# A change to a kernel

A Trainium2 kernel in raw Bass. Each change is traced through the code before it is run; then its result is given, and at the end why.

## The inputs

The reference program's inputs, by name, type and shape:

~~~text
x: float32 [64, 128, 160]
ctx_2048: float32 [64, 77, 256]
fside_S_0: float32 [128]
L0_xattn_a1_wq: float32 [160, 1280]
L0_xattn_a1_wk: float32 [160, 1280]
L0_xattn_a1_wv: float32 [160, 1280]
L0_xattn_a1_wo: float32 [1280, 160]
L0_xattn_a1_bo: float32 [160]
L0_xattn_a2_wq: float32 [160, 1280]
L0_xattn_a2_wk: float32 [256, 1280]
L0_xattn_a2_wv: float32 [256, 1280]
L0_xattn_a2_wo: float32 [1280, 160]
L0_xattn_a2_bo: float32 [160]
L0_xattn_ff_w1: float32 [160, 1280]
L0_xattn_ff_b1: float32 [1280]
L0_xattn_ff_w2: float32 [640, 160]
L0_xattn_ff_b2: float32 [160]
L0_xattn_ln1_g: float32 [160]
L0_xattn_ln1_b: float32 [160]
L0_xattn_ln2_g: float32 [160]
L0_xattn_ln2_b: float32 [160]
L0_xattn_ln3_g: float32 [160]
L0_xattn_ln3_b: float32 [160]
L1_xattn_W_q: float32 [160, 160]
L1_xattn_W_k: float32 [256, 160]
L1_xattn_W_v: float32 [256, 160]
L1_xattn_W_k_ip: float32 [256, 160]
L1_xattn_W_v_ip: float32 [256, 160]
L1_xattn_W_out: float32 [160, 160]
L1_xattn_b_out: float32 [160]
~~~

## The kernel

This version passes the check below. Parts that the changes do not touch are left out, as marked.

~~~python
import concourse.bass as bass
from concourse import mybir
from contextlib import ExitStack
def xattn_program(nc: bass.Bass, D, out: bass.AP):
    fp32 = mybir.dt.float32
    f32r = mybir.dt.float32r
    ALU = mybir.AluOpType
    ACT = mybir.ActivationFunctionType
    AX = mybir.AxisListType.X
    x_dram, ctx_dram = D["x"], D["ctx_2048"]
    B, N, C = x_dram.shape
    T, E = ctx_dram.shape[1:]
    H, DH = 20, 64
    INNER = H * DH
    FF = 4 * C
    GB = 4
    GROUPS = B // GB
    NP = H // 2
    HB = GB // 2
    HT = HB * 128
    U0 = NP * 2
    M = C - 128
    NIP = 4
    TT = T - NIP
    TS = T + NIP + 1
    D1 = C // H
    GS = TT + NIP + 1
    GV = GS + 2 * D1
# ... lines 29 to 33 left out
    NL0 = 2 * U0
    F = FF // 128
    L1_SLOT = [0, 1, 2, 3, 5, 7, 9, 11, 13, 15, 18, 21, 24, 27, 30, 33, 38, 41, 44, 47]
    FIRST, LAST = -1, 73
    UNIT = {}
    for s in range(60):
        UNIT[s] = NL0 + L1_SLOT.index(s) if s in L1_SLOT else s - sum(x < s for x in L1_SLOT)
    SLOT = {n: s for s, n in UNIT.items()}
    NORM_SLOT = {(0, 0): 1, (0, 1): 8, (1, 0): SLOT[9] + 7, (1, 1): SLOT[19] + 7, (2, 0): SLOT[29] + 7,
                 (3, 0): 63, (2, 1): SLOT[39] + 7, (3, 1): 70}
    NORMS = list(NORM_SLOT)
    REAL_NORMS = [kh for kh in NORMS if kh[0] < 3]
    FF_SLOT = [58, 59, 60, 61, 62] + [68, 68, 68, 69, 69]
    DOWN_SLOT = [63, 70]
    Q1_SLOT = [65, 72]
    PREP_SLOT = [24, 28]
    VIP_SLOT = 62
    K1_SLOT = {0: 71, 1: 15}
    CTX1_SLOT = {0: 64, 1: 65, 2: 14, 3: 23}
    TAIL_SLOT = [SLOT[NL0 + W1 * b + W1 - 1] + 5 for b in range(GB)]
    ctx = ExitStack()
    with ctx:
        def sb(name, shape, dt=fp32):
            return ctx.enter_context(nc.sbuf_tensor(name, shape, dt))
        def split_weights(name, n):
            return (sb(name + "_hi", [128, n], f32r), sb(name + "_lo", [128, n], f32r),
                    sb(name + "_rem", [128, n], f32r))
# ... lines 61 to 67 left out
        w_2 = sb("w_2", [128, FF // 128, C])
# ... lines 69 to 71 left out
        w_kip = sb("w_kip", [128, 2, C])
        w_vip = sb("w_vip", [128, 2, C])
        w_out = sb("w_out", [128, C])
        w_out_rem = sb("w_out_rem", [128, C])
        ln_g = sb("ln_g", [128, 3, C])
        ln_b = sb("ln_b", [128, 3, C])
        bias = sb("bias", [128, 4, C])
        b_1 = sb("b_1", [128, 2 * FF // 128])
        fside = sb("fside", [128, 1])
        ident = sb("ident", [128, 128])
        is_ip = sb("is_ip", [TS, 1])
        not_ip = sb("not_ip", [TS, 1])
        head_of_row = sb("head_of_row", [128, 4])
        own_head = sb("own_head", [H * NIP, H, D1])
        pick = sb("pick", [GB * NIP, GB, H * NIP])
        p_half = sb("p_half", [128, H])
        p_mhalf = sb("p_mhalf", [128, GB])
        xres = sb("xres", [128, GB, C])
        x1 = sb("x1", [128, GB, C])
        cin = sb("cin", [TS, HB, E])
        cT = sb("cT", [128, 2, 2, GB * TS], f32r)
        cipT = sb("cipT", [128, 2, GB * NIP])
        cst = sb("cst", [TS, 4, HB])
# ... lines 95 to 101 left out
        qk = sb("qk", [128, 2, 3, HT])
        v_sb = sb("v_sb", [128, 2, HB, 4, DH + 1])
        SE = sb("SE", [128, 3, 512])
        PTs = sb("PTs", [128, 2, 512])
        work = sb("work", [128, 1024])
        ON = work[:, 0:512].rearrange("p (i n) -> p i n", i=2)
        OTs = work[:, 512:1024].rearrange("p (i n) -> p i n", i=2)
        WOs = sb("WOs", [128, 2, HB, C])
        mx = sb("mx", [128, 2, 4])
        rs = sb("rs", [128, 2, 4])
        hT = sb("hT", [128, F, HT])
        gl = sb("gl", [128, 2, HT])
        q1T = sb("q1T", [128, 2, 2, HT])
        vip_sb = sb("vip_sb", [GB * NIP, C])
        vbd_sb = sb("vbd_sb", [H * NIP, 2, H, D1])
# ... lines 117 to 121 left out
        o1 = sb("o1", [128, 2, H, D1])
        sem4 = sb("sem4", [128, 2, H, NIP])
        ipTs = sb("ipTs", [H * NIP, 128])
        own16 = r20[:, 0, 0:16]
        gl_flat = gl[:, :, :].rearrange("p a n -> p (a n)")
        o1T, o1b = gl_flat[:, 0:256], gl_flat[:, 256:256 + C]
        kbd = hT[:, :, :].rearrange("p a n -> p (a n)")[:, 0:2 * HB * 4 * T]\
            .rearrange("p (r b h t) -> p r b h t", r=2, b=HB, h=4)
        csq = nx[0:TS, 0, :]
        gs = lt[:, :, :].rearrange("p b c -> p (b c)")[:, 0:4 * TT].rearrange("p (i t) -> p i t", i=4)
        PG = [ctx.enter_context(nc.psum_tensor(f"PG{i}", [128, 512], fp32)) for i in range(2)]
        PS = [ctx.enter_context(nc.psum_tensor(f"PS{i}", [128, 512], fp32)) for i in range(2)]
        PT = ctx.enter_context(nc.psum_tensor("PT", [128, 512], fp32))
        PV = ctx.enter_context(nc.psum_tensor("PV", [128, 512], fp32))
        PO = ctx.enter_context(nc.psum_tensor("PO", [128, 512], fp32))
        PW = ctx.enter_context(nc.psum_tensor("PW", [128, 512], fp32))
        def sem(name):
            return ctx.enter_context(nc.semaphore(name))
# ... lines 140 to 144 left out
        SPLITS = []
        for name, tiles in (("L0_xattn_a1_wq", w_q[0]), ("L0_xattn_a1_wk", w_k0), ("L0_xattn_a1_wv", w_v0),
                            ("L0_xattn_a2_wq", w_q[1]), ("L0_xattn_ff_w1", w_1), ("L1_xattn_W_q", w_q1)):
# ... lines 148 to 152 left out
            n = D[name].shape[1]
            for c in range(2):
                SPLITS.append(([(D[name][128 * c:128 * c + 128, :], 0, 128)], tile[:, c, 0, :], tile[:, c, 1, :], n))
        stage = [hT[:, :, :].rearrange("p a b -> p (a b)"), qk[:, :, :, :].rearrange("p a i b -> p (a i b)")]
        PLAIN = []
        for a, w in enumerate(("L0_xattn_a1_wo", "L0_xattn_a2_wo")):
            PLAIN.append((w_o[a][:, :, :], D[w].rearrange("(p k) n -> k p n", k=128)))
        PLAIN.append((w_2[:, :, :], D["L0_xattn_ff_w2"].rearrange("(p k) n -> k p n", k=128)))
        for w, t in (("L1_xattn_W_k_ip", w_kip), ("L1_xattn_W_v_ip", w_vip)):
            PLAIN.append((t[:, :, :], D[w].rearrange("(c k) n -> k c n", k=128)))
        PLAIN.append((w_out[:, :], D["L1_xattn_W_out"][0:128, :]))
        PLAIN.append((w_out_rem[96:128, :], D["L1_xattn_W_out"][128:C, :]))
        for k in range(3):
            PLAIN.append((ln_g[:, k, :], D[f"L0_xattn_ln{k + 1}_g"].partition_broadcast(128)))
            PLAIN.append((ln_b[:, k, :], D[f"L0_xattn_ln{k + 1}_b"].partition_broadcast(128)))
# ... lines 168 to 171 left out
        with nc.Block() as block:
            @block.sync
            def _(sp):
                count = [0, 0]
                for i, (parts, _, _, n) in enumerate(SPLITS):
                    if i >= 2:
                        sp.wait_ge(stage_used, i - 1)
                    for src, p0, p1 in parts:
                        sp.dma_start(stage[i % 2][p0:p1, 0:n], src).then_inc(stage_in[i % 2], 16)
            @block.scalar
            def _(act):
                for dst, src in PLAIN:
                    act.dma_start(dst, src, allow_slow_non_contiguous=True).then_inc(plain_in, 16)
                act.wait_ge(plain_in, 16 * len(PLAIN))
# ... lines 186 to 207 left out
            def _(pool):
                g = nc.gpsimd
                steps = [0]
                def done(ins):
                    steps[0] += 1
                    ins.then_inc(setup_pool, 1)
                    pool.wait_ge(setup_pool, steps[0])
# ... lines 215 to 229 left out
                done(g.tensor_tensor(head_of_row[:, :], own16[:, 0:4], own16[:, 4:8], ALU.add))
                done(g.tensor_tensor(head_of_row[:, :], head_of_row[:, :], own16[:, 8:12], ALU.add))
                done(g.tensor_tensor(head_of_row[:, :], head_of_row[:, :], own16[:, 12:16], ALU.add))
                done(g.memset(own_head[:, :, :], 1.0))
                done(g.affine_select(out=own_head[:, :, :], in_=own_head[:, :, :], compare_op=ALU.is_ge, fill=0.0,
                                     base=0, pattern=[[-NIP, H], [0, D1]], channel_multiplier=1))
                done(g.affine_select(out=own_head[:, :, :], in_=own_head[:, :, :], compare_op=ALU.is_ge, fill=0.0,
                                     base=NIP - 1, pattern=[[NIP, H], [0, D1]], channel_multiplier=-1))
                pk = pick[:, :, :].rearrange("p b (h n) -> p b h n", n=NIP)
                done(g.memset(pick[:, :, :], 0.0))
                done(g.affine_select(out=pk, in_=pk, compare_op=ALU.not_equal, fill=1.0, base=0,
                                     pattern=[[-NIP, GB], [0, H], [-1, NIP]], channel_multiplier=1))
        names = ["x_in", "c_in", "out_done0", "out_done1", "job_full",
                 "ln_stats", "ln_t", "rstd_done", "nx_done", "nT_act", "nT_dve", "bias_added",
                 "c_sq", "c_pow", "c_dve", "cT_act", "cT_dve",
                 "qk_done", "v_done",
# ... lines 246 to 251 left out
        S = {n: sem(n) for n in names}
        nums = sorted(x.num for x in S.values())
        assert nums == list(range(nums[0], nums[0] + len(nums)))
        def group_step(has_l0, has_l1, x_in, c_in, y_out):
            def unit_at(s):
                n = UNIT.get(s)
                return n if n is not None and (has_l0 if n < NL0 else has_l1) else None
            def l0_unit(s):
                n = unit_at(s)
                return n if n is not None and n < NL0 else None
            def norms_at(s):
                return [kh for kh in NORMS if has_l0 and NORM_SLOT[kh] == s]
            def preps_at(s):
                return [h for h in range(2) if has_l0 and PREP_SLOT[h] == s]
            PLACE = {unit_at(s): sum(unit_at(t) is not None for t in range(s)) for s in UNIT}
            def early_jobs(s):
                jobs = [("xT",) + kh for kh in norms_at(s - 1)]
                for b in range(GB):
                    for d, kind in ((2, "ipT"), (3, "ip"), (4, "oT1"), (5, "y")):
                        if has_l1 and s == TAIL_SLOT[b] + d:
                            jobs.append((kind, b))
                return jobs
            def mid_jobs(s):
                n = l0_unit(s + 2)
                return [("qk", n)] if n is not None else []
            def late_jobs(s):
                n = l0_unit(s - 1)
                jobs = [("v", n // 2)] if n is not None and n % 2 == 0 else []
                jobs += [("cT", h) for h in preps_at(s - 1)]
                for h in range(2):
                    if has_l0:
                        jobs += [("ff", i) for i in range(F * h, F * h + F) if FF_SLOT[i] == s]
                        if s == DOWN_SLOT[h]:
                            jobs.append(("down", h))
                        if s == Q1_SLOT[h]:
                            jobs.append(("q1", h))
                    if s == K1_SLOT[h] and (has_l1 if h else has_l0):
# ... lines 289 to 293 left out
            JOBS = [j for s in range(FIRST, LAST) for j in early_jobs(s) + mid_jobs(s) + late_jobs(s)]
            JOB = {name: n for n, name in enumerate(JOBS)}
            def nth(name):
                return sum(j[0] == name[0] for j in JOBS[:JOB[name] + 1])
            def read_out(name):
                last_read = {"xT": "nT_dve", "qk": "qk_done", "v": "v_done", "cT": "cT_dve", "ff": "h_done",
                             "down": "down_added", "q1": "q1_done", "k1": "kbd_done", "vip": "vip_done",
                             "ctx1": "gv_done", "ipT": "ipT_done", "ip": "o1_done", "oT1": "o1T_done", "y": "y_done"}
                return S[last_read[name[0]]], nth(name)
            def bank(name):
                return PG[JOB[name] % 2]
            with nc.Block() as block:
                def wait_gv_used(engine, b):
                    if has_l1:
                        engine.wait_ge(S["pv_done"], PLACE[NL0 + W1 * ((b + 2) % GB) + W1 - 1] + 1)
                @block.sync
                def _(sp):
                    def load_context(h):
                        for rows, t0, t1 in ((slice(0, T), 0, T), (slice(T, T + NIP), TT, T)):
                            sp.dma_start(cin[rows, :, :], c_in[HB * h:HB * h + HB, t0:t1, :].rearrange("b t e -> t b e"))\
                                .then_inc(S["c_in"], 16)
                    def store(b):
                        sp.wait_ge(S["y_done"], b + 1)
                        sp.dma_start(y_out[b], x1[:, b, :]).then_inc(S[f"out_done{b // HB}"], 16)
                    if has_l0:
                        sp.dma_start(xres[:, :, :], x_in.rearrange("b n c -> n b c")).then_inc(S["x_in"], 16)
                        load_context(0)
                    if has_l1:
                        store(0)
                    if has_l0:
                        sp.wait_ge(S["job_full"], JOB[("cT", 0)] + 1)
                        load_context(1)
                    if has_l1:
                        for b in range(1, GB):
                            store(b)
                        for h in range(2):
                            sp.wait_ge(S[f"out_done{h}"], 16 * HB)
                @block.tensor
                def _(pe):
# ... lines 333 to 335 left out
                    def rows160(ps, w, c0, h):
                        mm(ps, w[0][:, c0:c0 + 128], nT[:, h, 0, :], start=True, stop=False)
                        mm(ps, w[1][:, c0:c0 + 128], nT[:, h, 0, :], start=False, stop=False)
                        mm(ps, w[0][:, c0:c0 + 128], nT[:, h, 2, :], start=False, stop=False)
                        return mm(ps, w[2][:, c0:c0 + 128], nT[:, h, 1, :], start=False, stop=True)
                    def rows160_out(ps, w, c0, n, h, b):
                        t = slice(128 * b, 128 * b + 128)
                        mm(ps, nT[:, h, 0, t], w[0][:, c0:c0 + n], start=True, stop=False)
                        mm(ps, nT[:, h, 0, t], w[1][:, c0:c0 + n], start=False, stop=False)
                        mm(ps, nT[:, h, 2, t], w[0][:, c0:c0 + n], start=False, stop=False)
                        return mm(ps, nT[:, h, 1, t], w[2][:, c0:c0 + n], start=False, stop=True)
                    def ctx_cols(ps, w, c0, h):
                        for c in range(2):
                            for i, (hw, hc) in enumerate(SPLIT3):
                                last = mm(ps, w[:, c, hw, c0:c0 + 128], cT[:, c, hc, HB * TS * h:HB * TS * (h + 1)],
                                          start=(c == 0 and i == 0), stop=(c == 1 and i == 2))
                        return last
                    def ctx_rows(ps, w, c0, n, b, rows):
                        for c in range(2):
                            for i, (hw, hc) in enumerate(SPLIT3):
                                last = mm(ps, cT[:, c, hc, TS * b:TS * b + rows], w[:, c, hw, c0:c0 + n],
                                          start=(c == 0 and i == 0), stop=(c == 1 and i == 2))
                        return last
                    def job(name):
# ... lines 360 to 399 left out
                            rows160(ps[:, 0:HT], w_1, FF + 128 * t, h)
                            last = rows160(ps[:, HT:2 * HT], w_1, 128 * t, h)
                        elif kind == "down":
                            pe.wait_ge(S["h_done"], F * (i + 1))
                            for b in range(HB):
                                for t in range(F):
                                    last = mm(ps[:, C * b:C * b + C], hT[:, t, 128 * b:128 * b + 128], w_2[:, t, :],
                                              start=(t == 0), stop=(t == F - 1))
                        elif kind == "q1":
                            wait_nT(3, i)
                            for r in range(2):
# ... lines 411 to 422 left out
                        elif kind == "ctx1":
# ... lines 424 to 428 left out
                            if i < HB:
                                pe.wait_ge(S["vip_done"], 1)
                            last = mm(ps[0:H * NIP, TS + C:TS + 2 * C], pick[:, i, :], vip_sb[:, :], start=True, stop=True)
                        elif kind == "ipT":
                            pe.wait_ge(S["mask_done"], i + 1)
                            last = tr(ps[0:H * NIP, 0:128], sip[:, i % 2, :, :].rearrange("p h n -> p (h n)"), ident[:, :])
                        elif kind == "ip":
                            pe.wait_ge(S["ipT_done"], i + 1)
                            last = mm(ps[:, 0:C], ipTs[:, :], vbd_sb[:, i % 2, :, :].rearrange("p h d -> p (h d)"),
                                      start=True, stop=True)
                        elif kind == "oT1":
                            pe.wait_ge(S["o1_done"], i + 1)
                            tr(ps[:, 0:128], o1b[:, 0:128], ident[:, :])
                            last = tr(ps[:, 128:256], o1b[:, M:C], ident[:, :])
                        elif kind == "y":
                            pe.wait_ge(S["o1T_done"], i + 1)
                            mm(ps[:, 0:C], o1T[:, 0:128], w_out[:, :], start=True, stop=False)
                            last = mm(ps[:, 0:C], o1T[96:128, 128:256], w_out_rem[96:128, :], start=False, stop=True)
                        last.then_inc(S["job_full"], 1)
                    def wait_nT(k, h):
                        pe.wait_ge(S["nT_act"], NORMS.index((k, h)) + 1)
                        pe.wait_ge(S["nT_dve"], NORMS.index((k, h)) + 1)
                    def scores(n):
                        place = PLACE[n]
                        if place >= 2:
                            pe.wait_ge(S["sub_done"], place - 1)
                        ps = PS[place % 2]
                        if n < NL0:
                            J, kstep = (N, 128) if n < U0 else (T, TS)
                            pe.wait_ge(S["qk_done"], n + 1)
                            for i in range(4):
                                b, k = i // 2, qk[:, n % 2, 1 + i % 2, :]
# ... lines 461 to 472 left out
                    def probs_transposed(n):
                        place = PLACE[n]
                        pe.wait_ge(S["exp_done"], place + 1)
                        if place >= 1:
                            pe.wait_ge(S["pts_done"], place)
                        for i in range(4):
                            J = K0[n // U0] if n < NL0 else TT
                            last = tr(PT[0:J, 128 * i:128 * i + 128], SE[:, place % 3, J * i:J * i + J], ident[:, :])
                        last.then_inc(S["pt_done"], 1)
                    def probs_v(n):
# ... lines 483 to 486 left out
                        if n < NL0:
                            pe.wait_ge(S["v_done"], n // 2 + 1)
                            J = K0[n // U0]
# ... lines 490 to 504 left out
                    def out_transposed(n):
                        pe.wait_ge(S["on_done"], PLACE[n] + 1)
                        if n >= 1:
                            pe.wait_ge(S["ots_done"], n)
                        for b in range(HB):
                            last = tr(PO[:, 128 * b:128 * b + 128], ON[:, n % 2, 128 * b:128 * b + 128], ident[:, :])
                        last.then_inc(S["ot_done"], 1)
                    def out_projected(n):
                        pe.wait_ge(S["ots_done"], n + 1)
                        if n >= 1:
                            pe.wait_ge(S["wos_done"], n)
                        for b in range(HB):
                            last = mm(PW[:, C * b:C * b + C], OTs[:, n % 2, 128 * b:128 * b + 128],
                                      w_o[n // U0][:, n % NP, :], start=True, stop=True)
                        last.then_inc(S["wo_done"], 1)
# ... lines 520 to 537 left out
                def _(act):
                    a_ = nc.scalar.activation
                    def take(name):
                        act.wait_ge(S["job_full"], JOB[name] + 1)
                        return bank(name)
                    def job(name):
                        kind, i = name[0], name[-1]
                        if kind == "cT":
                            w = HB * TS
                            a_(cT[:, :, 0, w * i:w * i + w], take(name)[:, 0:2 * w].rearrange("p (c n) -> p c n", c=2),
                               ACT.Copy).then_inc(S["cT_act"], 1)
                        elif kind == "xT":
                            a_(nT[:, i, 0:2, :].rearrange("p r n -> p (r n)"), take(name)[:, :], ACT.Copy)\
# ... lines 551 to 558 left out
                        elif kind == "ff":
                            h, t = i // F, i % F
                            ps = take(name)
                            if i >= 2:
                                act.wait_ge(S["h_done"], i - 1)
                            a_(gl[:, i % 2, :], ps[:, 0:HT], ACT.Gelu, bias=b_1[:, F + t:F + t + 1])\
                                .then_inc(S["gelu_done"], 1)
                        elif kind == "q1":
                            a_(q1T[:, i, :, :].rearrange("p r n -> p (r n)"), take(name)[:, :], ACT.Copy)\
                                .then_inc(S["q1_done"], 1)
                        elif kind == "ctx1":
                            ps = take(name)
                            wait_gv_used(act, i)
                            a_(gv[:, i % 2, :, D1:D1 + TT], ps[0:TT, 0:TT].unsqueeze(1).to_broadcast([TT, NP, TT]), ACT.Copy)
                            a_(gv[:, i % 2, :, D1 + TT:D1 + T],
                               ps[0:TT, T:T + NIP].unsqueeze(1).to_broadcast([TT, NP, NIP]), ACT.Copy)\
                                .then_inc(S["gram_done"], 1)
                        elif kind == "ipT":
                            a_(ipTs[:, :], take(name)[0:H * NIP, 0:128], ACT.Copy).then_inc(S["ipT_done"], 1)
                        elif kind == "oT1":
                            a_(o1T, take(name)[:, 0:256], ACT.Copy).then_inc(S["o1T_done"], 1)
                    def wo_out(n):
                        act.wait_ge(S["wo_done"], n + 1)
                        if n >= 2:
                            act.wait_ge(S["x_done"], n - 1)
                        a_(WOs[:, n % 2, :, :].rearrange("p b c -> p (b c)"), PW[:, 0:HB * C], ACT.Copy)\
                            .then_inc(S["wos_done"], 1)
                    def pt_out(n):
                        place = PLACE[n]
                        act.wait_ge(S["pt_done"], place + 1)
                        if place >= 2:
                            act.wait_ge(S["pv_done"], place - 1)
                        J = K0[n // U0] if n < NL0 else TT
                        a_(PTs[0:J, place % 2, :], PT[0:J, :], ACT.Copy).then_inc(S["pts_done"], 1)
                    def ot_out(n):
                        act.wait_ge(S["ot_done"], n + 1)
                        if n >= 2:
                            act.wait_ge(S["wo_done"], n - 1)
                        a_(OTs[:, n % 2, :], PO[:, 0:HT], ACT.Copy).then_inc(S["ots_done"], 1)
                    def exp(n):
                        act.wait_ge(S["sub_done"], PLACE[n] + 1)
                        J, scale = (K0[n // U0], SCALE0) if n < NL0 else (TT, SCALE1)
                        e = SE[:, PLACE[n] % 3, 0:4 * J]
                        a_(e, e, ACT.Exp, scale=scale).then_inc(S["exp_done"], 1)
                    def context_squares(h):
                        act.wait_ge(S["c_in"], 32 * (h + 1))
                        if h:
                            act.wait_ge(S["c_dve"], HB * h)
                        for b in range(HB):
                            if b + h:
                                act.wait_ge(S["c_sq"], HB * h + b)
                            a_(csq, cin[:, b, :], ACT.Square, accum_out=cst[:, 0, b:b + 1]).then_inc(S["c_sq"], 1)
# ... lines 611 to 633 left out
                def _(dve):
                    v = nc.vector
                    chain = [0]
                    def then(ins):
                        chain[0] += 1
                        ins.then_inc(S["d_chain"], 1)
                        dve.wait_ge(S["d_chain"], chain[0])
                    def take(name):
                        dve.wait_ge(S["job_full"], JOB[name] + 1)
                        return bank(name)
                    def norm_stats(k, h):
                        if k == 0:
                            dve.wait_ge(S["x_in"], 16)
                        else:
                            dve.wait_ge(S["x_done"], U0 * (k - 1) + NP * (h + 1))
                        x = xres[:, HB * h:HB * h + HB, :]
                        for b in range(HB):
                            last = v.bn_stats(st6[:, b, :], x[:, b, :])
                        then(last)
                        for b in range(HB):
                            last = v.bn_aggr(mv[:, b, :], st6[:, b, :])
                        last.then_inc(S["ln_stats"], 1)
# ... lines 656 to 671 left out
                                                          ALU.mult, ALU.add)
                        last.then_inc(S["nx_done"], 1)
                    def l1_input(h):
                        dve.wait_ge(S["down_added"], h + 1)
                        x = x1[:, HB * h:HB * h + HB, :]
                        v.tensor_copy(nx[:, :, 0:128], x[:, :, 0:128])
                        for b in range(HB):
                            last = v.tensor_copy(nx[:, b, 128:256].rearrange("p (r m) -> p r m", m=M),
                                                 x[:, b, 128:C].unsqueeze(1).to_broadcast([128, 4, M]))
                        last.then_inc(S["nx_done"], 1)
                    def context_scale(h):
                        dve.wait_ge(S["c_pow"], h + 1)
                        then(v.tensor_scalar(cst[:, 2, :], cst[:, 1, :], EPS_L2, None, ALU.max))
                        then(v.reciprocal(cst[:, 3, :], cst[:, 2, :]))
                        then(v.tensor_scalar(cst[:, 2, :], cst[:, 3, :], is_ip[:, 0:1], not_ip[:, 0:1], ALU.mult, ALU.add))
                        for b in range(HB):
                            v.tensor_scalar(cin[:, b, :], cin[:, b, :], cst[:, 2, b:b + 1], None, ALU.mult)\
                                .then_inc(S["c_dve"], 1)
                    def job(name):
# ... lines 691 to 702 left out
                        elif kind == "xT":
                            ps = take(name)
                            dve.wait_ge(S["nT_act"], NORMS.index(name[1:]) + 1)
                            v.tensor_tensor(nT[:, i, 2, :], ps[:, 0:HT], nT[:, i, 0, :].bitcast(fp32), ALU.subtract)
                            v.tensor_tensor(nT[64:128, i, 1, :], ps[64:128, HT:2 * HT], nT[64:128, i, 1, :].bitcast(fp32),
# ... lines 708 to 712 left out
                        elif kind == "ff":
                            h, t = i // F, i % F
                            ps = take(name)
                            dve.wait_ge(S["gelu_done"], i + 1)
                            v.scalar_tensor_tensor(hT[:, t, :], ps[:, HT:2 * HT], b_1[:, t:t + 1], gl[:, i % 2, :],
                                                   ALU.add, ALU.mult).then_inc(S["h_done"], 1)
                        elif kind == "down":
                            ps = take(name)
                            dve.wait_ge(S["bias_added"], NORMS.index((2, i)) + 1)
                            if has_l1:
                                dve.wait_ge(S[f"out_done{i}"], 16 * HB)
                            v.tensor_tensor(x1[:, HB * i:HB * i + HB, :], ps[:, 0:HB * C].rearrange("p (b c) -> p b c", c=C),
                                            xres[:, HB * i:HB * i + HB, :], ALU.add)\
                                .then_inc(S["down_added"], 1)
                        elif kind == "k1":
                            ps, kw, iw = take(name), HB * TS, HB * NIP
                            for r in range(2):
# ... lines 730 to 740 left out
                        elif kind == "vip":
                            v.tensor_copy(vip_sb[:, :], take(name)[0:GB * NIP, 0:C]).then_inc(S["vip_done"], 1)
                        elif kind == "ctx1":
                            ps = take(name)
                            dve.wait_ge(S["gram_done"], nth(name))
                            wait_gv_used(dve, i)
                            for h in range(2):
                                v.tensor_copy(gv[:, i % 2, :, (D1 + GS) * h:(D1 + GS) * h + D1],
                                              ps[0:TT, TS:TS + C].rearrange("p (q h d) -> p q h d", h=2, d=D1)[:, :, h, :])
                            v.tensor_tensor(vbd_sb[:, i % 2, :, :],
                                            ps[0:H * NIP, TS + C:TS + 2 * C].rearrange("p (h d) -> p h d", d=D1),
                                            own_head[:, :, :], ALU.mult).then_inc(S["gv_done"], 1)
                        elif kind == "ip":
                            v.tensor_tensor(o1b, take(name)[:, 0:C], o1[:, i % 2, :, :].rearrange("p h d -> p (h d)"),
                                            ALU.add).then_inc(S["o1_done"], 1)
                        elif kind == "y":
                            v.tensor_tensor(x1[:, i, :], take(name)[:, 0:C], x1[:, i, :], ALU.add).then_inc(S["y_done"], 1)
                    def softmax_in(n):
                        place = PLACE[n]
                        dve.wait_ge(S["s_done"], place + 1)
                        J, step = (K0[n // U0],) * 2 if n < NL0 else (TT, T)
                        e = SE[:, place % 3, 0:4 * J]
                        sc = PS[place % 2][:, 0:4 * step].rearrange("p (i j) -> p i j", j=step)
                        v.tensor_reduce(mx[:, place % 2, :], sc[:, :, 0:J], AX, ALU.max).then_inc(S["mx_done"], 1)
                        dve.wait_ge(S["mx_done"], place + 1)
                        if place >= 3:
                            dve.wait_ge(S["pt_done"], place - 2)
                        last = v.tensor_tensor(e.rearrange("p (i j) -> p i j", j=J), sc[:, :, 0:J],
                                               mx[:, place % 2, :].unsqueeze(2).to_broadcast([128, 4, J]), ALU.subtract)
                        if n >= NL0:
                            b, w = (n - NL0) // W1, (n - NL0) % W1
                            last = v.tensor_copy(sip[:, b % 2, 4 * w:4 * w + 4, :], sc[:, :, TT:T])
                        last.then_inc(S["sub_done"], 1)
# ... lines 774 to 802 left out
                    def image_scores(b):
                        k, e = b % 2, sip[:, b % 2, :, :]
                        dve.wait_ge(S["n20_done"], b + 1)
                        then(v.tensor_tensor(r20[:, 1, :], r20[:, 0, :], rr[:, k, :], ALU.mult))
                        then(v.tensor_scalar(r20[:, 2, :], r20[:, 1, :], EPS_L2, None, ALU.max))
                        then(v.reciprocal(r20[:, 3, :], r20[:, 2, :]))
                        then(v.scalar_tensor_tensor(sem4[:, k, :, :], sem4[:, k, :, :], SEM_SCALE,
                                                    r20[:, 3, :].unsqueeze(2).to_broadcast([128, H, NIP]), ALU.mult, ALU.mult))
                        then(v.scalar_tensor_tensor(e, e, SCALE1, sem4[:, k, :, :], ALU.mult, ALU.add))
                        then(v.tensor_reduce(r20[:, 1, :], e, AX, ALU.max))
                        v.tensor_tensor(e, e, r20[:, 1, :].unsqueeze(2).to_broadcast([128, H, NIP]), ALU.subtract)\
                            .then_inc(S["sip_done"], 1)
                    def image_probs(b):
                        e = sip[:, b % 2, :, :]
                        dve.wait_ge(S["sipe_done"], b + 1)
                        then(v.tensor_reduce(r20[:, 2, :], e, AX, ALU.add))
                        then(v.reciprocal(r20[:, 3, :], r20[:, 2, :]))
                        then(v.tensor_scalar(r20[:, 2, :], r20[:, 3, :], fside[:, 0:1], None, ALU.mult))
                        v.tensor_tensor(e, e, r20[:, 2, :].unsqueeze(2).to_broadcast([128, H, NIP]), ALU.mult)\
                            .then_inc(S["mask_done"], 1)
# ... lines 823 to 853 left out
                    def then(ins):
                        own[0] += 1
                        ins.then_inc(S["pool_own"], 1)
                        pool.wait_ge(S["pool_own"], own[0])
                    def rstd_of(k, h):
                        pool.wait_ge(S["ln_stats"], REAL_NORMS.index((k, h)) + 1)
                        then(g.tensor_scalar(vp[:, :].unsqueeze(2), mv[:, :, 1:2], EPS_LN, None, ALU.add))
                        g.tensor_tensor(rstd[:, :], vp[:, :], p_mhalf[:, 0:HB], ALU.pow).then_inc(S["rstd_done"], 1)
                    def add_bias(k, h):
                        x = xres[:, HB * h:HB * h + HB, :]
                        if k < 3:
                            pool.wait_ge(S["ln_t"], REAL_NORMS.index((k, h)) + 1)
                        else:
                            x = x1[:, HB * h:HB * h + HB, :]
                            pool.wait_ge(S["nx_done"], NORMS.index((k, h)) + 1)
                        g.tensor_tensor(x, x, bias[:, k, :].unsqueeze(1).to_broadcast([128, HB, C]), ALU.add)\
                            .then_inc(S["bias_added"], 1)
                    def add_out(n):
                        a, h = n // U0, n // NP % 2
                        pool.wait_ge(S["wos_done"], n + 1)
                        if n % NP == 0:
                            pool.wait_ge(S["bias_added"], NORMS.index((a, h)) + 1)
                        if n >= 1:
                            pool.wait_ge(S["x_done"], n)
                        x = xres[:, HB * h:HB * h + HB, :]
                        g.tensor_tensor(x, x, WOs[:, n % 2, :, :], ALU.add).then_inc(S["x_done"], 1)
# ... lines 880 to 900 left out
_INS = ['x', 'ctx_2048', 'fside_S_0',
# ... lines 902 to 907 left out
def kernel(**inputs):
# ... lines 909 to 914 left out
    for name in _INS:
        a = _np.ascontiguousarray(inputs[name])
        arrays[f"in_{name}_dram"] = a
        aps[name] = nc.dram_tensor(f"in_{name}_dram", a.shape, _mybir.dt.from_np(a.dtype), kind="ExternalInput").ap()
    out = nc.dram_tensor("out_dram", inputs["x"].shape, _mybir.dt.float32, kind="ExternalOutput").ap()
# ... lines 920 to 923 left out
~~~

## The check

Each version is built for the chip and then run in the instruction-level simulator with its race detector on. The run must end, and the outputs must be finite and agree with the reference within bounds. A version can fail by a data race, a semaphore race, a deadlock, NaN or inf, wrong values, a read of memory that it has not written, or a refusal by the build. The simulator fills memory that was never written with NaN and refuses most reads of bytes that still belong to an earlier tile.

## Change 1, to the kernel above

~~~diff
--- before.py
+++ after.py
@@ -34,22 +34,19 @@
     NL0 = 2 * U0
     F = FF // 128
     L1_SLOT = [0, 1, 2, 3, 5, 7, 9, 11, 13, 15, 18, 21, 24, 27, 30, 33, 38, 41, 44, 47]
-    FIRST, LAST = -1, 73
+    FIRST, LAST = -1, 66
     UNIT = {}
     for s in range(60):
         UNIT[s] = NL0 + L1_SLOT.index(s) if s in L1_SLOT else s - sum(x < s for x in L1_SLOT)
     SLOT = {n: s for s, n in UNIT.items()}
-    NORM_SLOT = {(0, 0): 1, (0, 1): 8, (1, 0): SLOT[9] + 7, (1, 1): SLOT[19] + 7, (2, 0): SLOT[29] + 7,
-                 (3, 0): 63, (2, 1): SLOT[39] + 7, (3, 1): 70}
-    NORMS = list(NORM_SLOT)
-    REAL_NORMS = [kh for kh in NORMS if kh[0] < 3]
-    FF_SLOT = [58, 59, 60, 61, 62] + [68, 68, 68, 69, 69]
-    DOWN_SLOT = [63, 70]
-    Q1_SLOT = [65, 72]
+    NORM_SLOT = {(0, 0): 1, (2, 1): 2, (3, 1): 9, (0, 1): 13, (1, 0): SLOT[9] + 7, (1, 1): SLOT[19] + 7,
+                 (2, 0): SLOT[29] + 7, (3, 0): 63}
+    FF_SLOT = [60, 60, 61, 61, 62] + [4, 4, 6, 6, 8]
+    Q1_SLOT = [65, 11]
     PREP_SLOT = [24, 28]
     VIP_SLOT = 62
-    K1_SLOT = {0: 71, 1: 15}
-    CTX1_SLOT = {0: 64, 1: 65, 2: 14, 3: 23}
+    K1_SLOT = {0: 60, 1: 15}
+    CTX1_SLOT = {0: 63, 1: 64, 2: 14, 3: 23}
     TAIL_SLOT = [SLOT[NL0 + W1 * b + W1 - 1] + 5 for b in range(GB)]
     ctx = ExitStack()
     with ctx:
@@ -72,7 +69,7 @@
         w_kip = sb("w_kip", [128, 2, C])
         w_vip = sb("w_vip", [128, 2, C])
         w_out = sb("w_out", [128, C])
-        w_out_rem = sb("w_out_rem", [128, C])
+        small = sb("small", [128, C])
         ln_g = sb("ln_g", [128, 3, C])
         ln_b = sb("ln_b", [128, 3, C])
         bias = sb("bias", [128, 4, C])
@@ -82,13 +79,14 @@
         is_ip = sb("is_ip", [TS, 1])
         not_ip = sb("not_ip", [TS, 1])
         head_of_row = sb("head_of_row", [128, 4])
-        own_head = sb("own_head", [H * NIP, H, D1])
+        own_head = small[0:H * NIP, :].rearrange("p (h d) -> p h d", d=D1)
         pick = sb("pick", [GB * NIP, GB, H * NIP])
         p_half = sb("p_half", [128, H])
         p_mhalf = sb("p_mhalf", [128, GB])
         xres = sb("xres", [128, GB, C])
         x1 = sb("x1", [128, GB, C])
-        cin = sb("cin", [TS, HB, E])
+        shared = sb("shared", [128, HB, E])
+        cin, gl = shared[0:TS, :, :], shared[:, :, :]
         cT = sb("cT", [128, 2, 2, GB * TS], f32r)
         cipT = sb("cipT", [128, 2, GB * NIP])
         cst = sb("cst", [TS, 4, HB])
@@ -109,8 +107,8 @@
         WOs = sb("WOs", [128, 2, HB, C])
         mx = sb("mx", [128, 2, 4])
         rs = sb("rs", [128, 2, 4])
-        hT = sb("hT", [128, F, HT])
-        gl = sb("gl", [128, 2, HT])
+        hT = sb("hT", [128, 2, HT])
+        kbd = sb("kbd", [128, 2, HB, 4, T])
         q1T = sb("q1T", [128, 2, 2, HT])
         vip_sb = sb("vip_sb", [GB * NIP, C])
         vbd_sb = sb("vbd_sb", [H * NIP, 2, H, D1])
@@ -122,11 +120,8 @@
         o1 = sb("o1", [128, 2, H, D1])
         sem4 = sb("sem4", [128, 2, H, NIP])
         ipTs = sb("ipTs", [H * NIP, 128])
+        o1T = sb("o1T", [128, 256])
         own16 = r20[:, 0, 0:16]
-        gl_flat = gl[:, :, :].rearrange("p a n -> p (a n)")
-        o1T, o1b = gl_flat[:, 0:256], gl_flat[:, 256:256 + C]
-        kbd = hT[:, :, :].rearrange("p a n -> p (a n)")[:, 0:2 * HB * 4 * T]\
-            .rearrange("p (r b h t) -> p r b h t", r=2, b=HB, h=4)
         csq = nx[0:TS, 0, :]
         gs = lt[:, :, :].rearrange("p b c -> p (b c)")[:, 0:4 * TT].rearrange("p (i t) -> p i t", i=4)
         PG = [ctx.enter_context(nc.psum_tensor(f"PG{i}", [128, 512], fp32)) for i in range(2)]
@@ -153,7 +148,7 @@
             n = D[name].shape[1]
             for c in range(2):
                 SPLITS.append(([(D[name][128 * c:128 * c + 128, :], 0, 128)], tile[:, c, 0, :], tile[:, c, 1, :], n))
-        stage = [hT[:, :, :].rearrange("p a b -> p (a b)"), qk[:, :, :, :].rearrange("p a i b -> p (a i b)")]
+        stage = [SE[:, :, :].rearrange("p a b -> p (a b)"), qk[:, :, :, :].rearrange("p a i b -> p (a i b)")]
         PLAIN = []
         for a, w in enumerate(("L0_xattn_a1_wo", "L0_xattn_a2_wo")):
             PLAIN.append((w_o[a][:, :, :], D[w].rearrange("(p k) n -> k p n", k=128)))
@@ -161,7 +156,7 @@
         for w, t in (("L1_xattn_W_k_ip", w_kip), ("L1_xattn_W_v_ip", w_vip)):
             PLAIN.append((t[:, :, :], D[w].rearrange("(c k) n -> k c n", k=128)))
         PLAIN.append((w_out[:, :], D["L1_xattn_W_out"][0:128, :]))
-        PLAIN.append((w_out_rem[96:128, :], D["L1_xattn_W_out"][128:C, :]))
+        PLAIN.append((small[96:128, :], D["L1_xattn_W_out"][128:C, :]))
         for k in range(3):
             PLAIN.append((ln_g[:, k, :], D[f"L0_xattn_ln{k + 1}_g"].partition_broadcast(128)))
             PLAIN.append((ln_b[:, k, :], D[f"L0_xattn_ln{k + 1}_b"].partition_broadcast(128)))
@@ -230,16 +225,16 @@
                 done(g.tensor_tensor(head_of_row[:, :], own16[:, 0:4], own16[:, 4:8], ALU.add))
                 done(g.tensor_tensor(head_of_row[:, :], head_of_row[:, :], own16[:, 8:12], ALU.add))
                 done(g.tensor_tensor(head_of_row[:, :], head_of_row[:, :], own16[:, 12:16], ALU.add))
-                done(g.memset(own_head[:, :, :], 1.0))
-                done(g.affine_select(out=own_head[:, :, :], in_=own_head[:, :, :], compare_op=ALU.is_ge, fill=0.0,
+                done(g.memset(own_head, 1.0))
+                done(g.affine_select(out=own_head, in_=own_head, compare_op=ALU.is_ge, fill=0.0,
                                      base=0, pattern=[[-NIP, H], [0, D1]], channel_multiplier=1))
-                done(g.affine_select(out=own_head[:, :, :], in_=own_head[:, :, :], compare_op=ALU.is_ge, fill=0.0,
+                done(g.affine_select(out=own_head, in_=own_head, compare_op=ALU.is_ge, fill=0.0,
                                      base=NIP - 1, pattern=[[NIP, H], [0, D1]], channel_multiplier=-1))
                 pk = pick[:, :, :].rearrange("p b (h n) -> p b h n", n=NIP)
                 done(g.memset(pick[:, :, :], 0.0))
                 done(g.affine_select(out=pk, in_=pk, compare_op=ALU.not_equal, fill=1.0, base=0,
                                      pattern=[[-NIP, GB], [0, H], [-1, NIP]], channel_multiplier=1))
-        names = ["x_in", "c_in", "out_done0", "out_done1", "job_full",
+        names = ["x_in0", "x_in1", "c_in", "out_done0", "out_done1", "job_full",
                  "ln_stats", "ln_t", "rstd_done", "nx_done", "nT_act", "nT_dve", "bias_added",
                  "c_sq", "c_pow", "c_dve", "cT_act", "cT_dve",
                  "qk_done", "v_done",
@@ -259,8 +254,12 @@
             def l0_unit(s):
                 n = unit_at(s)
                 return n if n is not None and n < NL0 else None
+            def late_half(k, h):
+                return k >= 2 and h == 1
+            NORMS = [kh for kh in NORM_SLOT if (has_l1 if late_half(*kh) else has_l0)]
+            REAL_NORMS = [kh for kh in NORMS if kh[0] < 3]
             def norms_at(s):
-                return [kh for kh in NORMS if has_l0 and NORM_SLOT[kh] == s]
+                return [kh for kh in NORMS if NORM_SLOT[kh] == s]
             def preps_at(s):
                 return [h for h in range(2) if has_l0 and PREP_SLOT[h] == s]
             PLACE = {unit_at(s): sum(unit_at(t) is not None for t in range(s)) for s in UNIT}
@@ -279,10 +278,10 @@
                 jobs = [("v", n // 2)] if n is not None and n % 2 == 0 else []
                 jobs += [("cT", h) for h in preps_at(s - 1)]
                 for h in range(2):
-                    if has_l0:
-                        jobs += [("ff", i) for i in range(F * h, F * h + F) if FF_SLOT[i] == s]
-                        if s == DOWN_SLOT[h]:
-                            jobs.append(("down", h))
+                    if has_l1 if h else has_l0:
+                        tiles = range(F * h, F * h + F)
+                        jobs += [("down", i) for i in tiles if FF_SLOT[i] + 1 == s]
+                        jobs += [("ff", i) for i in tiles if FF_SLOT[i] == s]
                         if s == Q1_SLOT[h]:
                             jobs.append(("q1", h))
                     if s == K1_SLOT[h] and (has_l1 if h else has_l0):
@@ -315,8 +314,14 @@
                     def store(b):
                         sp.wait_ge(S["y_done"], b + 1)
                         sp.dma_start(y_out[b], x1[:, b, :]).then_inc(S[f"out_done{b // HB}"], 16)
+                    def load_x(h):
+                        sp.dma_start(xres[:, HB * h:HB * h + HB, :], x_in[HB * h:HB * h + HB].rearrange("b n c -> n b c"))\
+                            .then_inc(S[f"x_in{h}"], 16)
                     if has_l0:
-                        sp.dma_start(xres[:, :, :], x_in.rearrange("b n c -> n b c")).then_inc(S["x_in"], 16)
+                        load_x(0)
+                        if has_l1:
+                            sp.wait_ge(S["down_added"], F)
+                        load_x(1)
                         load_context(0)
                     if has_l1:
                         store(0)
@@ -400,11 +405,10 @@
                             rows160(ps[:, 0:HT], w_1, FF + 128 * t, h)
                             last = rows160(ps[:, HT:2 * HT], w_1, 128 * t, h)
                         elif kind == "down":
-                            pe.wait_ge(S["h_done"], F * (i + 1))
+                            pe.wait_ge(S["h_done"], nth(("ff", i)))
                             for b in range(HB):
-                                for t in range(F):
-                                    last = mm(ps[:, C * b:C * b + C], hT[:, t, 128 * b:128 * b + 128], w_2[:, t, :],
-                                              start=(t == 0), stop=(t == F - 1))
+                                last = mm(ps[:, C * b:C * b + C], hT[:, nth(name) % 2, 128 * b:128 * b + 128], w_2[:, i % F, :],
+                                          start=True, stop=True)
                         elif kind == "q1":
                             wait_nT(3, i)
                             for r in range(2):
@@ -438,12 +442,13 @@
                                       start=True, stop=True)
                         elif kind == "oT1":
                             pe.wait_ge(S["o1_done"], i + 1)
-                            tr(ps[:, 0:128], o1b[:, 0:128], ident[:, :])
-                            last = tr(ps[:, 128:256], o1b[:, M:C], ident[:, :])
+                            o = o1[:, i % 2, :, :].rearrange("p h d -> p (h d)")
+                            tr(ps[:, 0:128], o[:, 0:128], ident[:, :])
+                            last = tr(ps[:, 128:256], o[:, M:C], ident[:, :])
                         elif kind == "y":
                             pe.wait_ge(S["o1T_done"], i + 1)
                             mm(ps[:, 0:C], o1T[:, 0:128], w_out[:, :], start=True, stop=False)
-                            last = mm(ps[:, 0:C], o1T[96:128, 128:256], w_out_rem[96:128, :], start=False, stop=True)
+                            last = mm(ps[:, 0:C], o1T[96:128, 128:256], small[96:128, :], start=False, stop=True)
                         last.then_inc(S["job_full"], 1)
                     def wait_nT(k, h):
                         pe.wait_ge(S["nT_act"], NORMS.index((k, h)) + 1)
@@ -559,9 +564,9 @@
                         elif kind == "ff":
                             h, t = i // F, i % F
                             ps = take(name)
-                            if i >= 2:
-                                act.wait_ge(S["h_done"], i - 1)
-                            a_(gl[:, i % 2, :], ps[:, 0:HT], ACT.Gelu, bias=b_1[:, F + t:F + t + 1])\
+                            if nth(name) > 2:
+                                act.wait_ge(S["h_done"], nth(name) - 2)
+                            a_(gl[:, nth(name) % 2, :], ps[:, 0:HT], ACT.Gelu, bias=b_1[:, F + t:F + t + 1])\
                                 .then_inc(S["gelu_done"], 1)
                         elif kind == "q1":
                             a_(q1T[:, i, :, :].rearrange("p r n -> p (r n)"), take(name)[:, :], ACT.Copy)\
@@ -576,7 +581,7 @@
                         elif kind == "ipT":
                             a_(ipTs[:, :], take(name)[0:H * NIP, 0:128], ACT.Copy).then_inc(S["ipT_done"], 1)
                         elif kind == "oT1":
-                            a_(o1T, take(name)[:, 0:256], ACT.Copy).then_inc(S["o1T_done"], 1)
+                            a_(o1T[:, :], take(name)[:, 0:256], ACT.Copy).then_inc(S["o1T_done"], 1)
                     def wo_out(n):
                         act.wait_ge(S["wo_done"], n + 1)
                         if n >= 2:
@@ -643,8 +648,8 @@
                         return bank(name)
                     def norm_stats(k, h):
                         if k == 0:
-                            dve.wait_ge(S["x_in"], 16)
-                        else:
+                            dve.wait_ge(S[f"x_in{h}"], 16)
+                        elif not late_half(k, h):
                             dve.wait_ge(S["x_done"], U0 * (k - 1) + NP * (h + 1))
                         x = xres[:, HB * h:HB * h + HB, :]
                         for b in range(HB):
@@ -672,7 +677,7 @@
                                                           ALU.mult, ALU.add)
                         last.then_inc(S["nx_done"], 1)
                     def l1_input(h):
-                        dve.wait_ge(S["down_added"], h + 1)
+                        dve.wait_ge(S["down_added"], nth(("down", F * h + F - 1)))
                         x = x1[:, HB * h:HB * h + HB, :]
                         v.tensor_copy(nx[:, :, 0:128], x[:, :, 0:128])
                         for b in range(HB):
@@ -713,17 +718,21 @@
                         elif kind == "ff":
                             h, t = i // F, i % F
                             ps = take(name)
-                            dve.wait_ge(S["gelu_done"], i + 1)
-                            v.scalar_tensor_tensor(hT[:, t, :], ps[:, HT:2 * HT], b_1[:, t:t + 1], gl[:, i % 2, :],
+                            dve.wait_ge(S["gelu_done"], nth(name))
+                            v.scalar_tensor_tensor(hT[:, nth(name) % 2, :], ps[:, HT:2 * HT], b_1[:, t:t + 1], gl[:, nth(name) % 2, :],
                                                    ALU.add, ALU.mult).then_inc(S["h_done"], 1)
                         elif kind == "down":
+                            h, t = i // F, i % F
                             ps = take(name)
-                            dve.wait_ge(S["bias_added"], NORMS.index((2, i)) + 1)
-                            if has_l1:
-                                dve.wait_ge(S[f"out_done{i}"], 16 * HB)
-                            v.tensor_tensor(x1[:, HB * i:HB * i + HB, :], ps[:, 0:HB * C].rearrange("p (b c) -> p b c", c=C),
-                                            xres[:, HB * i:HB * i + HB, :], ALU.add)\
-                                .then_inc(S["down_added"], 1)
+                            if t == 0:
+                                dve.wait_ge(S["bias_added"], NORMS.index((2, h)) + 1)
+                                if has_l1 and h == 0:
+                                    dve.wait_ge(S["out_done0"], 16 * HB)
+                            else:
+                                dve.wait_ge(S["down_added"], nth(name) - 1)
+                            x = (x1 if t else xres)[:, HB * h:HB * h + HB, :]
+                            v.tensor_tensor(x1[:, HB * h:HB * h + HB, :], ps[:, 0:HB * C].rearrange("p (b c) -> p b c", c=C),
+                                            x, ALU.add).then_inc(S["down_added"], 1)
                         elif kind == "k1":
                             ps, kw, iw = take(name), HB * TS, HB * NIP
                             for r in range(2):
@@ -749,11 +758,13 @@
                                               ps[0:TT, TS:TS + C].rearrange("p (q h d) -> p q h d", h=2, d=D1)[:, :, h, :])
                             v.tensor_tensor(vbd_sb[:, i % 2, :, :],
                                             ps[0:H * NIP, TS + C:TS + 2 * C].rearrange("p (h d) -> p h d", d=D1),
-                                            own_head[:, :, :], ALU.mult).then_inc(S["gv_done"], 1)
+                                            own_head, ALU.mult).then_inc(S["gv_done"], 1)
                         elif kind == "ip":
-                            v.tensor_tensor(o1b, take(name)[:, 0:C], o1[:, i % 2, :, :].rearrange("p h d -> p (h d)"),
-                                            ALU.add).then_inc(S["o1_done"], 1)
+                            o = o1[:, i % 2, :, :].rearrange("p h d -> p (h d)")
+                            v.tensor_tensor(o, take(name)[:, 0:C], o, ALU.add).then_inc(S["o1_done"], 1)
                         elif kind == "y":
+                            if i % HB == 0 and late_half(3, i // HB):
+                                dve.wait_ge(S["bias_added"], NORMS.index((3, 1)) + 1)
                             v.tensor_tensor(x1[:, i, :], take(name)[:, 0:C], x1[:, i, :], ALU.add).then_inc(S["y_done"], 1)
                     def softmax_in(n):
                         place = PLACE[n]
~~~

### Trace

1. Hunks in order.
- Constants: `LAST` 73→66; `NORM_SLOT` puts (2,1),(3,1) at slots 2 and 9 and (0,1) at 13; `FF_SLOT`, `Q1_SLOT`, `K1_SLOT`, `CTX1_SLOT` change; `DOWN_SLOT` is gone.
- Buffers: `small` holds `own_head` (rows 0:80) and the last rows of `w_out`; `shared` holds `cin` and `gl`; `hT` becomes two slots; `kbd` and `o1T` get their own memory; `o1b` goes, `o1` is updated in place; `stage[0]` moves to `SE`.
- Semaphores: `x_in` becomes `x_in0`, `x_in1`.
- `NORMS` becomes per step; the late half (k>=2, h=1) runs when `has_l1`.
- Jobs: one `down` per ff tile, summed into `x1`; q1(1) moves to slot 11.
- SP: x is loaded by halves, the second after `down_added >= F`.
- PE, ACT, DVE: `ff`/`down` indices via `nth`; `out_done1` wait removed; `y` gains a wait on `bias_added`.

2. Slots. With this `L1_SLOT`, L0 units 0, 9, 10, 19, 29, 39 sit at slots 4, 20, 22, 35, 49, 59. Norms run at 1, 2, 9, 13, 27, 42, 56, 63, and the dictionary has that order, so `NORMS.index` counts match program order in each kind of step. An L1-only step has [(2,1),(3,1)]; an L0-only step has the other six.

3. Is `hT` overwritten before its `down` reads it? Late half: slot 4 ff5, ff6; slot 5 down5, down6; slot 6 ff7, ff8; slot 7 their downs; slot 8 ff9; slot 9 down9. `nth` gives 1..5, then 6..10 for the early half when both run. The early half puts ff0, ff1 at 60; down0, down1, ff2, ff3 at 61 (downs are appended first); down2, down3, ff4 at 62; down4 at 63. DVE writes slot `nth % 2` only after `take(name)`, and PE issued down n-2 before ff n. The Trainium skill's TensorE page says matmuls complete in program order, so `job_full` of ff n covers that read. Reading uses `hT[:, nth(name) % 2, ...]` with the same count. Closed.

4. `gl`: Gelu number n waits `h_done >= n-2`; DVE waits `gelu_done >= nth`. At n=6 in a full step the wait is 4, with five late increments available. Both use the same parity.

5. `gl` against `cin`: can a context DMA land on live `gl`? In a full step SP executes `sp.wait_ge(S["down_added"], F)` before `load_context(0)`. FF=640, so F=5. The fifth increment is down9, which follows ff9's `h_done` through PE, hence every late read and write of `gl`. At the other end, the Gelu at slot 60 takes ff0's `job_full`, a count above cT(1) at slot 29, so the transposes reading `cin` are over, and the scaling before them. In an L0-only step no late ff exists. Widths: the region is HB*E per partition against 2*HT; `cT` has two chunks of 128, so E=256=HT. Closed.

6. `xres` half 1: down5 reads `xres` after `bias_added` for (2,1), later tiles read `x1`. `load_x(1)` sits behind five `down_added`. Norm (0,1) waits `x_in1`, and SP's wait depends on nothing that needs `x_in1`: slots 2 to 9 come first on each engine. Is there a cycle through `store`? `store(0)` comes after the loads, and late downs no longer wait for an output. Half 0 loads at once; its last reader, down0, belonged to the previous block. The late norm drops its `x_done` wait because its ten adds belong to that block as well.

7. `x1`: down with t>0 waits `down_added >= nth-1`, the preceding in-place addition. Half 0 waits `out_done0 >= 32` at slot 61; y(0), y(1) are at 15 and 25, so the stores come first. Half 1's old outputs were drained by SP's final waits in the previous step. `l1_input(1)` needs count 5, `l1_input(0)` needs 10 in a full step or 5 in L0-only. y(2) at slot 40 waits `bias_added` for (3,1); y(3) follows on DVE; the half-0 bias is from the previous block.

8. Does norm at slot 9 come before down9 at slot 9 on DVE, a deadlock? The former pair was norm (3,0) at 63 with down at 63, which could only progress with norms after late jobs on DVE. The new pairs 9/9 and 63/63 have the same relation, and ff9 at 8 feeds it.

9. Norms at slots 1 and 2 share `nx`. Part of `norm_out` is left out. The DVE norm work follows the early jobs of its slot; xT(0,0) is an early job of slot 2, and DVE's `take` there waits for PE's transposes of the first `nx`. So norm (2,1) writes `nx` after that read. `csq` at slot 24 comes after xT(0,1) at 14, which ACT took.

10. q1(1) now writes `q1T[:,1]` in the block that reads it. Units for b=2 start at slot 18; part of `scores` is left out. Does some printed wait order ACT's write? `bank` alternates and `read_out` gives `q1_done` for the reuse of that PG bank. Jobs ipT(0) at 12, ip(0) at 13, oT1(0) at 14 follow, so PE passes that reuse before slot 18, provided the partly omitted `job` applies `read_out` as its name and table imply. `nT` half 1 goes (2,1) at 3, (3,1) at 10, q1 at 11, (0,1) at 14, with the first unit-10 use at slot 20: no overlap.

11. `kbd` has its own memory; k1(0) at 60 comes after the last L1 scores at 47, and PE order with `job_full` covers it. Formerly `hT` overwrote it each step, so no persistent zeros were relied upon. vip at 62 precedes ctx1(0) at 63.

12. `o1` is now read by PE. oT1(0) is at 14; b=2 units, same parity, begin at 18, and their output follows a later PE `pv_done`. oT1(1) at 24 against b=3 from 33 is similar. ACT's `o1T` rewrite needs a later oT1 job, issued after the y matmuls. The DVE addition has one PSUM and one SBUF input, legal.

13. `small`: H*NIP=80 rows for the Pool masks, DMA rows 96:128; disjoint. The matmul keeps both operands at partition 96. `SE` has 1536 columns against 1280 staged at most in the former `hT`. Each `down` matmul has `start=True, stop=True` and separate 160-column ranges of one bank, so clearing bits harms no sum.

14. Space: -768 (`hT`), +16T (`kbd`), -512, -160, +256 words. The old view needed 16T<=1280, so growth is at most 96 words, 384 bytes per partition. The full total cannot be formed.

15. `LAST=66` ends at slot 65, which is unit 39's slot +6. The old (2,1) norm stood at +7 and needed all its `x_done`; an `add_out` at +6 or earlier fits. The slot of `add_out` is left out and supports no finding.

16. No fault follows from the printed lines. The riskiest new access is the context load over `gl`, closed by `sp.wait_ge(S["down_added"], F)`; next is the `q1T` read, closed through bank reuse. The remaining doubt is the shortened tail. The forecast is a pass.

Verdict before the run: it passes the check (chance of passing: 77 in 100).

### Result

The version passed the check.

## Why change 1 passed

A near version failed with a semaphore race:

~~~text
SemaphoreRace: DVE (I-2817) waits for semaphore $106 x_in >= 16, which can be met by SP (I-282) (incremented it to 16) and also by SP (I-283) (incremented it to 32): on hardware the wait may pass after either.
~~~

From that version to this one (the hunks that bear on the fault; 3 others are left out):

~~~diff
--- before.py
+++ after.py
@@ -235,5 +235,5 @@
                 done(g.affine_select(out=pk, in_=pk, compare_op=ALU.not_equal, fill=1.0, base=0,
                                      pattern=[[-NIP, GB], [0, H], [-1, NIP]], channel_multiplier=1))
-        names = ["x_in", "c_in", "out_done0", "out_done1", "job_full",
+        names = ["x_in0", "x_in1", "c_in", "out_done0", "out_done1", "job_full",
                  "ln_stats", "ln_t", "rstd_done", "nx_done", "nT_act", "nT_dve", "bias_added",
                  "c_sq", "c_pow", "c_dve", "cT_act", "cT_dve",
@@ -317,5 +317,5 @@
                     def load_x(h):
                         sp.dma_start(xres[:, HB * h:HB * h + HB, :], x_in[HB * h:HB * h + HB].rearrange("b n c -> n b c"))\
-                            .then_inc(S["x_in"], 16)
+                            .then_inc(S[f"x_in{h}"], 16)
                     if has_l0:
                         load_x(0)
@@ -649,5 +649,5 @@
                     def norm_stats(k, h):
                         if k == 0:
-                            dve.wait_ge(S["x_in"], 16 * (h + 1))
+                            dve.wait_ge(S[f"x_in{h}"], 16)
                         elif not late_half(k, h):
                             dve.wait_ge(S["x_done"], U0 * (k - 1) + NP * (h + 1))
~~~

The easiest break is the split x load. With `has_l0` and no `has_l1`, nothing stands between `load_x(0)` and `load_x(1)`: `sp.wait_ge(S["down_added"], F)` runs only under `has_l1`. Both DMAs can be in flight when the first norm waits. The passing version gives each load its own count, `.then_inc(S[f"x_in{h}"], 16)`, and the norm waits `dve.wait_ge(S[f"x_in{h}"], 16)`, so 16 means that half has landed.

The near version raised one `x_in` for both and waited `16 * (h + 1)`. Its message names SP I-282 and I-283 as both able to meet DVE I-2817's `>= 16`. The block is likely the one without `has_l1`; in a full step the SP wait needs late downs that DVE reaches only after norm (0,0).

The deciding rule is in the message: different increments may meet one wait. The Trainium skill's DMA page gives the chip side: two DMAs in flight sharing a semaphore can fill the count between them before the first has landed. That harm was not run here.

In a full step, the `down_added` wait also keeps the second x half and the context off live `xres` and `gl`.

The trace in hindsight. The forecast was right. Step 6 came closest: it has norm (0,1) wait on `x_in1` and shows no cycle through SP. It never asked whether two loads in an L0-only step could meet one wait, so the near version's risk was passed by, not closed. Steps 3 to 5 and 7 close the `hT`, `gl` and `x1` reuse with printed lines.



Step 9 leaned on the left-out parts of `norm_out` and the norm order in DVE's loop, step 10 on left-out parts of `scores` and `job`, and step 15 on the unseen slot of `add_out`. The pass settles these doubts for the simulator: no race, deadlock or lost tail with `LAST` at 66. It settles nothing about the chip.

To carry over. When one DMA load is split in two, check each kind of step, including those where a conditional wait between the loads is absent, for whether a wait on the first can be met by the second; a semaphore per load keeps the counts apart.
